# Re-routing of the buffer-reuse waits for the normalised-row store in the attention phase and for the expert accumulator `y` in the FFN phase

A Trainium2 kernel in raw Bass, reviewed for correctness before it was run.

## The reference

~~~python
import numpy as np
import jax
import jax.numpy as jnp
def _softmax(x, axis=-1):
    return jax.nn.softmax(x, axis=axis)
def _gelu(x):
    return jax.nn.gelu(x, approximate=True)
def _silu(x):
    return jax.nn.silu(x)
def _sigmoid(x):
    return jax.nn.sigmoid(x)
def _layernorm(x, axis=-1, eps=1e-05):
    m = jnp.mean(x, axis=axis, keepdims=True)
    v = jnp.var(x, axis=axis, keepdims=True)
    return (x - m) / jnp.sqrt(v + eps)
def _scatter_add(tgt, idx, src, axis=0):
    return tgt.at[idx].add(src)
def _segment_sum(src, seg, n):
    return jax.ops.segment_sum(src, seg, n)
kernel_name = 'mk_flamingo_gated_d1_seqx_r2_f8ad22'
def setup_inputs(seed: int=0):
    np.random.seed(seed)
    _w = jnp.asarray
    def _rec_inputs():
        import jax
        import jax.numpy as jnp
        _rk = jax.random.key(seed)
        x = 7.22e-05 + 1 * jax.random.normal(jax.random.fold_in(_rk, 1), (2, 2048, 512), jnp.float32)
        _lenS = 2048 - jax.random.randint(jax.random.fold_in(_rk, 7), (2,), 0, max(1, 2048 // 4) + 1, jnp.int32)
        _lenS2 = 77 - jax.random.randint(jax.random.fold_in(_rk, 8), (2,), 0, max(1, 77 // 4) + 1, jnp.int32)
        _ctx_1024P = jax.random.normal(jax.random.fold_in(_rk, 11), (2, 16, 512), jnp.float32)
        _ctx_1024c = jax.random.dirichlet(jax.random.fold_in(_rk, 511), 0.3 * jnp.ones((16,), jnp.float32), (2, 77))
        _ctx_1024t = jnp.einsum('bsk,bkd->bsd', _ctx_1024c, _ctx_1024P)
        _ctx_1024t = _ctx_1024t * jax.lax.rsqrt(jnp.mean(jnp.square(_ctx_1024t)) + 1e-12) * 0.953939
        ctx_1024 = -1.52775e-05 + 0.999936 * (_ctx_1024t + 0.3 * jax.random.normal(jax.random.fold_in(_rk, 611), (2, 77, 512), jnp.float32))
        _g = jax.random.normal(jax.random.fold_in(_rk, 9001), (2, 1), jnp.float32)
        _g = jnp.sign(_g) * jnp.maximum(jnp.abs(_g), 1.0) + (_g == 0) * 1.0
        g_xattn = _g[0]
        g_ffn = _g[1]
        return (x, ctx_1024, g_xattn, g_ffn)
    x, ctx_1024, g_xattn, g_ffn = _rec_inputs()
    def _L0_xattn_setup():
        import jax, jax.numpy as jnp
        import numpy as np
        HIDDEN = 512
        key = jax.random.key(seed)
        ks = jax.random.split(key, 8)
        s = 1.0 / np.sqrt(HIDDEN)
        return {'query': jax.random.normal(ks[0], (8, 512, HIDDEN), dtype=jnp.float32), 'ref': jax.random.normal(ks[1], (8, 2048, HIDDEN), dtype=jnp.float32), 'Wq': jax.random.normal(ks[2], (HIDDEN, HIDDEN), dtype=jnp.float32) * s, 'bq': jax.random.normal(ks[3], (HIDDEN,), dtype=jnp.float32) * s, 'Wk': jax.random.normal(ks[4], (HIDDEN, HIDDEN), dtype=jnp.float32) * s, 'bk': jax.random.normal(ks[5], (HIDDEN,), dtype=jnp.float32) * s, 'Wv': jax.random.normal(ks[6], (HIDDEN, HIDDEN), dtype=jnp.float32) * s, 'bv': jax.random.normal(ks[7], (HIDDEN,), dtype=jnp.float32) * s}
    _L0_xattn_all = _L0_xattn_setup()
    _L0_xattn_in = {k: v for k, v in _L0_xattn_all.items() if k in ('Wq', 'bq', 'Wk', 'bk', 'Wv', 'bv')}
    del _L0_xattn_all
    def _L0_ffn_setup():
        import jax, jax.numpy as jnp
        import numpy as np
        NUM_EXPERTS = 8
        TOP_K = 2
        CAPACITY_FACTOR = 1.25
        key = jax.random.key(seed)
        k1, k2, k3, k4, k5 = jax.random.split(key, 5)
        B, S, H, I, E = (4, 1024, 512, 2048, NUM_EXPERTS)
        return {'hidden_states': jax.random.normal(k1, (B, S, H), dtype=jnp.float32), 'router_gate': jax.random.normal(k2, (H, E), dtype=jnp.float32) * 0.02, 'gate_w': jax.random.normal(k3, (E, H, I), dtype=jnp.float32) * 0.02, 'up_w': jax.random.normal(k4, (E, H, I), dtype=jnp.float32) * 0.02, 'down_w': jax.random.normal(k5, (E, I, H), dtype=jnp.float32) * 0.02}
    _L0_ffn_all = _L0_ffn_setup()
    _L0_ffn_in = {k: v for k, v in _L0_ffn_all.items() if k in ('router_gate', 'gate_w', 'up_w', 'down_w')}
    del _L0_ffn_all
    return {'x': x, 'ctx_1024': ctx_1024, 'g_xattn': g_xattn, 'g_ffn': g_ffn, 'L0_xattn_Wq': _L0_xattn_in['Wq'], 'L0_xattn_bq': _L0_xattn_in['bq'], 'L0_xattn_Wk': _L0_xattn_in['Wk'], 'L0_xattn_bk': _L0_xattn_in['bk'], 'L0_xattn_Wv': _L0_xattn_in['Wv'], 'L0_xattn_bv': _L0_xattn_in['bv'], 'L0_ffn_router_gate': _L0_ffn_in['router_gate'], 'L0_ffn_gate_w': _L0_ffn_in['gate_w'], 'L0_ffn_up_w': _L0_ffn_in['up_w'], 'L0_ffn_down_w': _L0_ffn_in['down_w']}
def reference(x, ctx_1024, g_xattn, g_ffn, L0_xattn_Wq, L0_xattn_bq, L0_xattn_Wk, L0_xattn_bk, L0_xattn_Wv, L0_xattn_bv, L0_ffn_router_gate, L0_ffn_gate_w, L0_ffn_up_w, L0_ffn_down_w):
    import jax
    import jax.numpy as jnp
    def _L0_xattn_ref(query, ref, Wq, bq, Wk, bk, Wv, bv):
        import jax, jax.numpy as jnp
        import numpy as np
        HIDDEN = 512
        norm_fact = 1.0 / np.sqrt(HIDDEN).astype(np.float32)
        Q = query @ Wq + bq
        K = ref @ Wk + bk
        V = ref @ Wv + bv
        scores = jnp.einsum('bqh,bkh->bqk', Q, K)
        attn = jax.nn.softmax(scores, axis=-1) * norm_fact
        return jnp.einsum('bqk,bkh->bqh', attn, V)
    def _L0_ffn_ref(hidden_states, router_gate, gate_w, up_w, down_w):
        import jax, jax.numpy as jnp
        import numpy as np
        NUM_EXPERTS = 8
        TOP_K = 2
        CAPACITY_FACTOR = 1.25
        B, S, H = hidden_states.shape
        E = router_gate.shape[1]
        K = TOP_K
        x = hidden_states.reshape(-1, H)
        T = x.shape[0]
        cap = int(CAPACITY_FACTOR * ((T * K + E - 1) // E))
        probs = jax.nn.softmax(x @ router_gate, axis=-1)
        topw, topi = jax.lax.top_k(probs, K)
        topw = topw / (topw.sum(-1, keepdims=True) + 1e-09)
        gates = jnp.zeros((T, E), x.dtype).at[jnp.arange(T)[:, None], topi].set(topw)
        top_g, tok_idx = jax.lax.top_k(gates.T, cap)
        xe = x[tok_idx]
        h = jax.nn.silu(jnp.einsum('ech,ehi->eci', xe, gate_w)) * jnp.einsum('ech,ehi->eci', xe, up_w)
        ye = jnp.einsum('eci,eih->ech', h, down_w) * top_g[..., None]
        out = jnp.zeros_like(x).at[tok_idx.reshape(-1)].add(ye.reshape(-1, H))
        return out.reshape(B, S, H)
    x = x + jnp.tanh(g_xattn[0]) * _L0_xattn_ref(_layernorm(x, axis=-1), ctx_1024, L0_xattn_Wq, L0_xattn_bq, L0_xattn_Wk, L0_xattn_bk, L0_xattn_Wv, L0_xattn_bv)
    x = x + jnp.tanh(g_ffn[0]) * _L0_ffn_ref(_layernorm(x, axis=-1), L0_ffn_router_gate, L0_ffn_gate_w, L0_ffn_up_w, L0_ffn_down_w)
    return x
_drawn_inputs = setup_inputs
def setup_inputs(seed=0):
    import zlib
    import numpy as np
    out = dict(_drawn_inputs(seed))
    spreads = {}
    factors = {'L0_xattn_bq': 23.304, 'L0_xattn_bk': 64.0, 'L0_xattn_bv': 34.303}
    for name, (base, spread) in spreads.items():
        noise = np.random.default_rng([zlib.crc32(name.encode()), seed]).standard_normal(out[name].shape)
        drawn = base * np.exp(spread * noise) if base else spread * noise
        out[name] = jnp.asarray(drawn.astype(out[name].dtype))
    for name, factor in factors.items():
        out[name] = (out[name] * factor).astype(out[name].dtype)
    return out
~~~

## The kernel before

This version passed the check below.

Parts that the change does not touch are left out, as marked.

~~~python
import concourse.bass as bass
from concourse import mybir
from contextlib import ExitStack
f32 = mybir.dt.float32
f32r = mybir.dt.float32r
bf16 = mybir.dt.bfloat16
i32 = mybir.dt.int32
ALU = mybir.AluOpType
ACT = mybir.ActivationFunctionType
AX = mybir.AxisListType
P = 128
B, S, H = 2, 2048, 512
T = B * S
KV = 77
E = 8
TOPK = 2
I = 2048
CAP = int(1.25 * ((T * TOPK + E - 1) // E))
HC = H // P
NT = T // P
GT = 4
NG = NT // GT
ST = CAP // P
DROPPED = 1 << 20
EPS = 1e-5
IC = 256
NI = IC // P
NCH = I // IC
BLOCKS = [(0, 512), (512, 512), (1024, 256)]
UNITS = NI * len(BLOCKS)
XPREP = 3
def flamingo_layer(nc, x, ctx_in, g_xattn, g_ffn, Wq, bq, Wk, bk, Wv, bv, router, gate_w, up_w, down_w, out):
    xn2_rows = nc.dram_tensor("xn2_rows", (T, H), f32, kind="Internal").ap()
# ... lines 34 to 39 left out
    with whole:
        def keeper(ctx):
            def sb(name, shape, dt=f32):
                return ctx.enter_context(nc.sbuf_tensor(name, shape, dt))
            def pb(name, shape, dt=f32):
                return ctx.enter_context(nc.psum_tensor(name, shape, dt))
            def sem(name):
                return ctx.enter_context(nc.semaphore(name))
# ... lines 48 to 50 left out
        def wait_alone(eng, s, value):
            name = {nc.gpsimd.engine: "pool", nc.vector.engine: "dve", nc.tensor.engine: "pe"}[eng.engine]
            eng.wait_ge(s, value)
            eng.sem_inc(waited[name], 1)
        ident = sb("ident", [P, P])
        ffn_tanh = sb("ffn_tanh", [P, 1])
# ... lines 57 to 72 left out
        with ExitStack() as ctx:
# ... lines 74 to 102 left out
            KT = sb("KT", [P, HC, B * KV])
# ... lines 104 to 124 left out
            stats2_done, mv2_done, rstd2_done = sem("stats2_done"), sem("mv2_done"), sem("rstd2_done")
            shift2_done = sem("shift2_done")
            xn_ready, xn_transposed, xnT_ready = sem("xn_ready"), sem("xn_transposed"), sem("xnT_ready")
            scores_done, negmax_done, exp_done = sem("scores_done"), sem("negmax_done"), sem("exp_done")
            ex_transposed, exT_ready, rsum_done = sem("ex_transposed"), sem("exT_ready"), sem("rsum_done")
            attn_done, x1_done = sem("attn_done"), sem("x1_done")
            xn2_ready, xn2_transposed, xn2T_ready = sem("xn2_ready"), sem("xn2_transposed"), sem("xn2T_ready")
            logits_done = sem("logits_done")
            x1_stored = [sem(f"x1_stored{n}") for n in range(2)]
            xn2_stored = [sem(f"xn2_stored{n}") for n in range(2)]
            block = ctx.enter_context(nc.Block())
            @block.sync
            def _(sp):
                sp.dma_start(ctx_s[:, :, :], ctx_in.rearrange("b k h -> k b h")).then_inc(small_in, 16)
                for n, v in enumerate((bq, bk, bv)):
                    sp.dma_start(bias_s[:, n, :], row(v)).then_inc(small_in, 16)
                sp.dma_start(g_s[:, 0:1], row(g_xattn).to_broadcast([P, 1])).then_inc(g_in, 16)
                sp.dma_start(g_s[:, 1:2], row(g_ffn).to_broadcast([P, 1])).then_inc(g_in, 16)
                sp.dma_start(xg[0][:, :, :], x_v[:, 0:GT, :]).then_inc(x_in[0], 16)
                sp.dma_start(Wk_s[:, :, :], Wk.rearrange("(k p) n -> p k n", p=P)).then_inc(k_in, 16)
                sp.dma_start(Wq_s[:, :, :], Wq.rearrange("(k p) n -> p k n", p=P)).then_inc(q_in, 16)
                sp.dma_start(Wv_s[:, :, :], Wv.rearrange("(k p) n -> p k n", p=P)).then_inc(v_in, 16)
                sp.dma_start(R_s[:, :, :], router.rearrange("(k p) n -> p k n", p=P)).then_inc(router_in, 16)
                sp.dma_start(xg[1][:, :, :], x_v[:, GT:2 * GT, :]).then_inc(x_in[1], 16)
                sp.dma_start(out[T:T + CAP, :].rearrange("(p a) h -> p (a h)", p=P),
                             x.rearrange("b s h -> (b s) h")[0:CAP, :].rearrange("(p a) h -> p (a h)", p=P))\
                  .then_inc(trash_filled, 16)
                with sp.Fori(1, NG // 2) as i:
                    for n in range(2):
                        sp.wait_ge(x1_stored[n], i * 16)
                        sp.wait_ge(xn2_ready, i * (2 * GT) + (n - 1) * GT)
                        sp.dma_start(xg[n][:, :, :], x_v[:, bass.ds(i * (2 * GT) + n * GT, GT), :])\
                          .then_inc(x_in[n], 16)
                for n in range(2):
                    load_chunk(sp, 0, n, n)
                sp.wait_ge(trash_filled, 16)
                for n in range(2):
                    sp.wait_ge(x1_stored[n], 16 * (NG // 2))
                    sp.wait_ge(xn2_stored[n], 16 * (NG // 2))
            @block.gpsimd
            def _(pool):
                pool.memset(ident[:, :], 0.0).then_inc(ident_zero, 1)
                pool.memset(half[:, :], -0.5).then_inc(half_ready, 1)
                pool.memset(ones[:, :], 1.0).then_inc(ones_ready, 1)
                pool.wait_ge(ident_zero, 1)
                pool.affine_select(out=ident[:, :], in_=ident[:, :], compare_op=ALU.not_equal, fill=1.0,
                                   base=0, pattern=[[-1, P]], channel_multiplier=1).then_inc(ident_ready, 1)
                pool.wait_ge(half_ready, 1)
                with pool.Fori(0, NG) as g:
                    wait_alone(pool, mv_done, g * GT + GT)
                    pool.tensor_scalar(veps[:, :], mv[:, :, 1], EPS, None, ALU.add).then_inc(veps_done, 1)
                    pool.wait_ge(veps_done, g + 1)
                    pool.tensor_tensor(rstd[:, :], veps[:, :], half[:, :], ALU.pow).then_inc(rstd_done, 1)
                    wait_alone(pool, mv2_done, g * GT + GT)
                    pool.tensor_scalar(veps2[:, :], mv2[:, :, 1], EPS, None, ALU.add).then_inc(veps2_done, 1)
                    pool.wait_ge(veps2_done, g + 1)
                    pool.tensor_tensor(rstd2[:, :], veps2[:, :], half[:, :], ALU.pow).then_inc(rstd2_done, 1)
                    pool.tensor_scalar(negmean2[:, :], mv2[:, :, 0], -1.0, None, ALU.mult).then_inc(rstd2_done, 1)
                    wait_alone(pool, rstd2_done, g * 2 + 2)
                    pool.tensor_tensor(shift2[:, :], negmean2[:, :], rstd2[:, :], ALU.mult).then_inc(shift2_done, 1)
            @block.vector
            def _(dve):
# ... lines 187 to 189 left out
                def group(i, n):
# ... lines 191 to 203 left out
                    dve.wait_ge(scores_done, t0 + GT)
                    nc.vector.tensor_reduce(negmax[:, :], sc[n][:, :, 0:KV], AX.X, ALU.max, negate=True)\
                      .then_inc(negmax_done, 1)
                    dve.wait_ge(exp_done, t0 + GT)
# ... lines 208 to 223 left out
            def _(act):
                act.wait_ge(g_in, 32)
                nc.scalar.activation(g_s[:, 0:1], g_s[:, 0:1], ACT.Tanh).then_inc(tanh_done, 1)
                nc.scalar.activation(ffn_tanh[:, :], g_s[:, 1:2], ACT.Tanh)
                pre = [0]
                def evacuate(dst, src, scale=None):
                    pre[0] += 1
                    act.wait_ge(pre_pe, pre[0])
                    if scale is None:
                        nc.scalar.activation(dst, src, ACT.Copy).then_inc(pre_act, 1)
                    else:
                        nc.scalar.activation(dst, src, ACT.Copy, scale=scale).then_inc(pre_act, 1)
                for b in range(B):
                    evacuate(ctxT[:, :, b * KV:(b + 1) * KV], tp[b][:, :, 0:KV])
                evacuate(bqT[:, :], tp[0][:, 0, 0:HC])
                for d in range(HC):
                    evacuate(KT[:, d, :], tp[(d + 1) % 2][:, 0:2, :].rearrange("p a n -> p (a n)")[:, 0:B * KV])
                evacuate(bqK[:, :], tp[1][0:1, 0:2, :].rearrange("p a n -> p (a n)")[:, 0:B * KV])
                for d in range(HC):
                    evacuate(WqT[:, d, :], tp[d % 2][:, :, :].rearrange("p a n -> p (a n)"))
                for d in range(HC):
                    evacuate(A_s[:, d, :], tp[d % 2][:, 0:2, :].rearrange("p a n -> p (a n)")[:, 0:B * KV])
                act.wait_ge(v_scale_ready, 1)
                for b in range(B):
                    evacuate(V_s[:, b, :], tp[b][0:KV, :, :].rearrange("p a n -> p (a n)"), v_scale[0:KV, :])
                def group(i, n):
                    t0 = i * (2 * GT) + n * GT
                    g1 = i * 2 + n + 1
                    for j in range(GT):
                        act.wait_ge(xn_transposed, t0 + (j + 1))
                        nc.scalar.activation(xnT[:, j, :, :], tp[j % 2][:, :, :], ACT.Copy).then_inc(xnT_ready, 1)
                    act.wait_ge(negmax_done, g1)
                    for j in range(GT):
                        nc.scalar.activation(ex[:, j, :], sc[n][:, j, 0:KV], ACT.Exp, bias=negmax[:, j:j + 1],
                                             scale=1.0, accum_out=esum[:, j:j + 1]).then_inc(exp_done, 1)
                    act.wait_ge(ex_transposed, t0 + GT)
                    nc.scalar.activation(exT[:, :, :], ep[0:KV, :, :], ACT.Copy).then_inc(exT_ready, 1)
                    act.wait_ge(shift2_done, g1)
                    act.wait_ge(xn2_stored[n], i * 16)
                    for j in range(GT):
                        nc.scalar.activation(xn2[n][:, j, :], xg[n][:, j, :], ACT.Identity,
                                             bias=shift2[:, j:j + 1], scale=rstd2[:, j:j + 1]).then_inc(xn2_ready, 1)
                    act.wait_ge(x1_done, t0 + GT)
                    act.dma_start(out_v[:, bass.ds(t0, GT), :], xg[n][:, :, :]).then_inc(x1_stored[n], 16)
                    for j in range(GT):
                        act.wait_ge(xn2_transposed, t0 + (j + 1))
                        nc.scalar.activation(xn2T[:, j, :, :], tp[j % 2][:, :, :], ACT.Copy).then_inc(xn2T_ready, 1)
                    act.wait_ge(xn2_ready, t0 + GT)
                    act.dma_start(xn2_v[:, bass.ds(t0, GT), :], xn2[n][:, :, :]).then_inc(xn2_stored[n], 16)
                with act.Fori(0, NG // 2) as i:
                    for n in range(2):
                        group(i, n)
            @block.tensor
            def _(pe):
                pe.wait_ge(ident_ready, 1)
                pe.wait_ge(ones_ready, 1)
                pe.wait_ge(small_in, 16 * 4)
                done = [0]
                def bank_free(last_reader):
                    if last_reader > 0:
                        pe.wait_ge(pre_act, last_reader)
                def flat(n):
                    return tp[n][:, :, :].rearrange("p a n -> p (a n)")
                def ended(last):
                    last.then_inc(pre_pe, 1)
                    done[0] += 1
                for b in range(B):
                    for k in range(HC):
                        last = nc.tensor.transpose(tp[b][:, k, 0:KV], ctx_s[:, b, k * P:(k + 1) * P],
# ... lines 293 to 388 left out
        with ExitStack() as ctx:
            sb, pb, sem = keeper(ctx)
            TE = [P, NT, E]
# ... lines 392 to 454 left out
            N_CONSTS = 11
            BITS = 30
# ... lines 457 to 476 left out
            @block.scalar
            def _(act):
                act.wait_ge(exp_in, 1)
                nc.scalar.activation(prob[:, :, :], shifted[:, :, :], ACT.Exp).then_inc(exp_out, 1)
            @block.vector
            def _(dve):
# ... lines 483 to 490 left out
                lg = logits[:, :, 0:E]
                then(nc.vector.tensor_reduce(tmax[:, :], lg, AX.X, ALU.max))
                nc.vector.tensor_tensor(shifted[:, :, :], lg, over_e(tmax[:, :]), ALU.subtract).then_inc(exp_in, 1)
                dve.wait_ge(exp_out, 1)
# ... lines 495 to 497 left out
                def top(values, best, hot_one):
                    then(nc.vector.tensor_reduce(best, values, AX.X, ALU.max))
                    then(nc.vector.tensor_tensor(tie[:, :, :], values, over_e(best), ALU.is_equal))
                    then(nc.vector.tensor_tensor(tie[:, :, :], tie[:, :, :], order[:, :].unsqueeze(1).to_broadcast(TE), ALU.mult))
                    then(nc.vector.tensor_reduce(pick[:, :], tie[:, :, :], AX.X, ALU.max))
                    then(nc.vector.tensor_tensor(hot_one, tie[:, :, :], over_e(pick[:, :]), ALU.is_equal))
                top(prob[:, :, :], top1[:, :], first_hot[:, :, :])
# ... lines 505 to 521 left out
                then(nc.vector.tensor_scalar(kept[:, :, :], gates[:, :, :], 0.0, None, ALU.is_gt))
                dve.sem_inc(kept_ready, 1)
                dve.wait_ge(counted, 1)
                then(nc.vector.tensor_reduce(counts[:, :], totals[:, :, :], AX.X, ALU.add))
                then(nc.vector.tensor_reduce(most[:, :], counts[:, :], AX.X, ALU.max))
                then(nc.vector.tensor_scalar(crowded[:, :], most[:, :], float(CAP), None, ALU.is_gt))
                dve.sem_inc(crowded_ready, 1)
                is_crowded = dve.value_load(crowded[0:1, 0:1], min_val=0, max_val=1)
                dve.nop()
                with dve.If(is_crowded == 1):
# ... lines 532 to 535 left out
                    with dve.Fori(0, BITS) as r:
# ... lines 537 to 542 left out
                        dve.wait_ge(step, at + 2)
                        dve.sem_inc(trial_ready, 1)
                        dve.wait_ge(trial_counted, r + 1)
                        nc.vector.tensor_reduce(reached[:, :], totals[:, :, :], AX.X, ALU.add).then_inc(step, 1)
# ... lines 547 to 557 left out
                    then(nc.vector.tensor_copy(kept[:, :, :], above[:, :, :]))
                    dve.sem_inc(trial_ready, 1)
                    dve.wait_ge(trial_counted, BITS + 1)
                    then(nc.vector.tensor_reduce(n_above[:, :], totals[:, :, :], AX.X, ALU.add))
# ... lines 562 to 565 left out
                    then(nc.vector.tensor_copy(kept[:, :, :], level[:, :, :]))
                    dve.sem_inc(trial_ready, 1)
                    dve.wait_ge(trial_counted, BITS + 2)
                    running(pos[:, :, :], totals[:, :, :])
# ... lines 570 to 572 left out
                    then(nc.vector.tensor_tensor(kept[:, :, :], above[:, :, :], level[:, :, :], ALU.add))
                    dve.sem_inc(trial_ready, 1)
                    dve.wait_ge(trial_counted, BITS + 3)
                    end_of_search = chain[0]
                with dve.Else():
                    dve.sem_inc(step, end_of_search - (base - 2))
                dve.nop()
                running(pos[:, :, :], totals[:, :, :])
# ... lines 581 to 590 left out
                def mark(e):
# ... lines 592 to 604 left out
                    then(nc.vector.tensor_copy(facts[n][:, :, :, 3], in_tile[:, :, :]))
                    dve.sem_inc(hot_ready, 1)
                def read(e):
                    n = e % 2
# ... lines 609 to 647 left out
        with ExitStack() as ctx:
            sb, pb, sem = keeper(ctx)
            wg_hd = [sb(f"wg_hd{n}", [P, HC, IC], f32r) for n in range(2)]
            wg_rs = [sb(f"wg_rs{n}", [P, HC, IC], f32r) for n in range(2)]
            wu_hd = [sb(f"wu_hd{n}", [P, HC, IC], f32r) for n in range(2)]
            wu_rs = [sb(f"wu_rs{n}", [P, HC, IC], f32r) for n in range(2)]
            wd_hd = [sb(f"wd_hd{n}", [P, NI, H], f32r) for n in range(2)]
            wd_rs = [sb(f"wd_rs{n}", [P, NI, H], f32r) for n in range(2)]
            xT_hd = [sb(f"xT_hd{n}", [P, HC, CAP], f32r) for n in range(2)]
            xT_rs = [sb(f"xT_rs{n}", [P, HC, CAP], f32r) for n in range(2)]
            xrow = [sb(f"xrow{n}", [P, H]) for n in range(XPREP)]
            h_hd = sb("h_hd", [P, NI, CAP], f32r)
            h_rs = sb("h_rs", [P, NI, CAP], f32r)
            silu = [sb(f"silu{n}", [P, 512]) for n in range(2)]
            hfull = [sb(f"hfull{n}", [P, 512]) for n in range(2)]
            y = sb("y", [P, ST, H])
            gate_now = sb("gate_now", [P, ST])
            gather_now = sb("gather_now", [P, XPREP], i32)
            scatter_now = sb("scatter_now", [P, ST], i32)
            heads = (wg_hd, wu_hd, wd_hd)
            rests = (wg_rs, wu_rs, wd_rs)
            pg = [pb(f"pg{n}", [P, 512]) for n in range(2)]
            pu = [pb(f"pu{n}", [P, 512]) for n in range(2)]
            py = [pb(f"py{n}", [P, H]) for n in range(2)]
            px = [pb(f"px{n}", [P, HC, P]) for n in range(2)]
            w_head_done, w_split = sem("w_head_done"), sem("w_split")
            row_in = [sem(f"row_in{n}") for n in range(XPREP)]
            row_transposed, xT_head_done, xT_split = sem("row_transposed"), sem("xT_head_done"), sem("xT_split")
            gate_done, up_done = sem("gate_done"), sem("up_done")
            silu_done, hfull_done, h_head_done, h_split = sem("silu_done"), sem("hfull_done"), sem("h_head_done"), sem("h_split")
            down_done, y_added, y_gated, y_scattered = sem("down_done"), sem("y_added"), sem("y_gated"), sem("y_scattered")
            gate_copied, index_copied = sem("gate_copied"), sem("index_copied")
            block = ctx.enter_context(nc.Block())
            PAIRS = NCH // 2
            XE = PAIRS * XPREP
            def row_buffer(t):
                return (t - ST) % XPREP
            def row_count(t):
                return 16 * sum(row_buffer(u) == row_buffer(t) for u in range(t + 1))
            FIRST = [row_count(ST - XPREP + j) for j in range(XPREP)]
            def first_tile(k):
                return (k * 5) // 2
            UNIT = [(c0, w, it) for c0, w in BLOCKS for it in range(NI)]
            @block.sync
            def _(sp):
                with sp.Fori(1, PAIRS) as k:
                    for n in range(2):
                        sp.wait_ge(w_split, k * 6 + (n * 3 - 3))
                        load_chunk(sp, 0, k * 2 + n, n)
                with sp.Fori(1, E) as e:
                    with sp.Fori(0, PAIRS) as k:
                        for n in range(2):
                            sp.wait_ge(w_split, e * (PAIRS * 6) + k * 6 + (n * 3 - 3))
                            load_chunk(sp, e, k * 2 + n, n)
                sp.wait_ge(w_split, 3 * (E * NCH - 1))
                load_chunk(sp, E - 1, NCH - 1, 0)
            @block.gpsimd
            def _(pool):
                gather_flat = gather_row[:, :, :].rearrange("p e t -> p (e t)")
                scatter_flat = scatter_row[:, :, :].rearrange("p e t -> p (e t)")
                for t in range(ST):
                    if t >= XPREP:
                        pool.wait_ge(row_transposed, t - XPREP + 1)
                    pool.indirect_dma_start(xrow[row_buffer(t)][:, :], None, xn2_rows,
                                            bass.IndirectOffsetOnAxis(ap=gather_row[:, 0, t:t + 1], axis=0))\
                        .then_inc(row_in[row_buffer(t)], 16)
                with pool.Fori(0, E) as e:
                    with pool.Fori(0, PAIRS) as k:
                        for j in range(XPREP):
                            pool.wait_ge(row_transposed, e * XE + k * XPREP + (ST + j - XPREP + 1))
                            pool.tensor_copy(gather_now[:, j:j + 1],
                                             gather_flat[:, bass.ds(e * ST + first_tile(k) + (ST + j), 1)])\
                                .then_inc(index_copied, 1)
                            wait_alone(pool, index_copied, e * (XE + 1) + k * XPREP + (j + 1))
                            pool.indirect_dma_start(xrow[j][:, :], None, xn2_rows,
                                                    bass.IndirectOffsetOnAxis(ap=gather_now[:, j:j + 1], axis=0))\
                                .then_inc(row_in[j], 16)
                    pool.tensor_copy(scatter_now[:, :], scatter_flat[:, bass.ds(e * ST, ST)]).then_inc(index_copied, 1)
                    pool.wait_ge(index_copied, e * (XE + 1) + (XE + 1))
                    for t in range(ST):
                        wait_alone(pool, y_gated, e * ST + (t + 1))
                        pool.indirect_dma_start(out, bass.IndirectOffsetOnAxis(ap=scatter_now[:, t:t + 1], axis=0),
                                                y[:, t, :], None, compute_op=ALU.add).then_inc(y_scattered, 16)
                    pool.wait_ge(y_scattered, e * (ST * 16) + ST * 16)
            @block.scalar
            def _(act):
                def split_weights(n, c, loaded):
                    act.wait_ge(w_loaded[n][c], loaded)
                    nc.scalar.activation(heads[c][n][:, :, :].rearrange("p a b -> p (a b)"), w_raw[n][c][:, :],
                                         ACT.Copy).then_inc(w_head_done, 1)
                def head_of_rows(par, t, bank, number):
                    act.wait_ge(row_transposed, number)
                    nc.scalar.activation(xT_hd[par][:, :, bass.ds(t * P, P)], px[bank][:, :, :], ACT.Copy)\
                      .then_inc(xT_head_done, 1)
                for c in range(3):
                    split_weights(0, c, 16)
                for t in range(ST):
                    head_of_rows(0, t, t % 2, t + 1)
                with act.Fori(0, E // 2) as p:
                    for par in range(2):
                        e = p * 2 + par
                        with act.Fori(0, PAIRS) as k:
                            m = e * PAIRS + k
                            for w in range(2):
                                u0 = m * (2 * UNITS) + w * UNITS
                                for q, (c0, width, it) in enumerate(UNIT):
                                    b = q % 2
                                    act.wait_ge(gate_done, u0 + (q + 1))
                                    nc.scalar.activation(silu[b][:, 0:width], pg[b][:, 0:width], ACT.Silu)\
                                      .then_inc(silu_done, 1)
                                    act.wait_ge(hfull_done, u0 + (q + 1))
                                    nc.scalar.activation(h_hd[:, it, c0:c0 + width], hfull[b][:, 0:width], ACT.Copy)\
                                      .then_inc(h_head_done, 1)
                                    if q < 3:
                                        split_weights(1 - w, q, m * 16 + (16 + 16 * w))
                                    elif w == 0:
                                        head_of_rows(1 - par, first_tile(k) + (q - 3), (q - 3) % 2,
                                                     m * XPREP + (ST + q - 2))
                        nc.scalar.activation(gate_now[:, :], slot_gate[:, bass.ds(e, 1), :].rearrange("p a t -> p (a t)"),
                                             ACT.Copy).then_inc(gate_copied, 1)
                        act.wait_ge(gate_copied, e + 1)
                        for t in range(ST):
                            act.wait_ge(y_added, e * (NCH * ST) + ((NCH - 1) * ST + t + 1))
                            nc.scalar.activation(y[:, t, :], y[:, t, :], ACT.Copy, scale=gate_now[:, t:t + 1])\
                              .then_inc(y_gated, 1)
            @block.vector
            def _(dve):
                def rest_of_weights(n, c, number):
                    dve.wait_ge(w_head_done, number)
                    nc.vector.tensor_tensor(rests[c][n][:, :, :].rearrange("p a b -> p (a b)"), w_raw[n][c][:, :],
                                            heads[c][n][:, :, :].rearrange("p a b -> p (a b)").bitcast(f32),
                                            ALU.subtract).then_inc(w_split, 1)
                def rest_of_rows(par, t, bank, number):
                    dve.wait_ge(xT_head_done, number)
                    nc.vector.tensor_tensor(xT_rs[par][:, :, bass.ds(t * P, P)], px[bank][:, :, :],
                                            xT_hd[par][:, :, bass.ds(t * P, P)].bitcast(f32), ALU.subtract)\
                      .then_inc(xT_split, 1)
                for c in range(3):
                    rest_of_weights(0, c, c + 1)
                for t in range(ST):
                    rest_of_rows(0, t, t % 2, t + 1)
                with dve.Fori(0, E // 2) as p:
                    for par in range(2):
                        e = p * 2 + par
                        with dve.Fori(0, PAIRS) as k:
                            m = e * PAIRS + k
                            for w in range(2):
                                u0 = m * (2 * UNITS) + w * UNITS
                                y0 = m * (2 * ST) + w * ST
                                for q, (c0, width, it) in enumerate(UNIT):
                                    b = q % 2
                                    dve.wait_ge(up_done, u0 + (q + 1))
                                    dve.wait_ge(silu_done, u0 + (q + 1))
                                    nc.vector.tensor_tensor(hfull[b][:, 0:width], silu[b][:, 0:width], pu[b][:, 0:width],
                                                            ALU.mult).then_inc(hfull_done, 1)
                                    dve.wait_ge(h_head_done, u0 + (q + 1))
                                    nc.vector.tensor_tensor(h_rs[:, it, c0:c0 + width], hfull[b][:, 0:width],
                                                            h_hd[:, it, c0:c0 + width].bitcast(f32), ALU.subtract)\
                                      .then_inc(h_split, 1)
                                    if q < 3:
                                        rest_of_weights(1 - w, q, m * 6 + (3 * w + 4 + q))
                                    elif w == 0:
                                        rest_of_rows(1 - par, first_tile(k) + (q - 3), (q - 3) % 2,
                                                     m * XPREP + (ST + q - 2))
                                def add_up(t):
                                    dve.wait_ge(down_done, y0 + (t + 1))
                                    nc.vector.tensor_tensor(y[:, t, :], py[t % 2][:, :], y[:, t, :], ALU.add)\
                                      .then_inc(y_added, 1)
                                if w == 0:
                                    dve.nop()
                                    with dve.If(k == 0):
                                        dve.wait_ge(y_scattered, e * (ST * 16))
                                        for t in range(ST):
                                            dve.wait_ge(down_done, y0 + (t + 1))
                                            nc.vector.tensor_copy(y[:, t, :], py[t % 2][:, :]).then_inc(y_added, 1)
                                    with dve.Else():
                                        for t in range(ST):
                                            add_up(t)
                                    dve.nop()
                                else:
                                    for t in range(ST):
                                        add_up(t)
            @block.tensor
            def _(pe):
                def transpose_rows(j, bank):
                    for k in range(HC):
                        last = nc.tensor.transpose(px[bank][:, k, :], xrow[j][:, k * P:(k + 1) * P], ident[:, :])
                    last.then_inc(row_transposed, 1)
                def three_passes(dst, pairs):
                    last = None
                    for n, ((lhd, lrs), (rhd, rrs)) in enumerate(pairs):
                        nc.tensor.matmul(dst, lhd, rhd, start=(n == 0), stop=False)
                        nc.tensor.matmul(dst, lhd, rrs, start=False, stop=False)
                        last = nc.tensor.matmul(dst, lrs, rhd, start=False, stop=(n == len(pairs) - 1))
                    return last
                for t in range(ST):
                    pe.wait_ge(row_in[row_buffer(t)], row_count(t))
                    if t >= 2:
                        pe.wait_ge(xT_split, t - 1)
                    transpose_rows(row_buffer(t), t % 2)
                with pe.Fori(0, E // 2) as p:
                    for par in range(2):
                        e = p * 2 + par
                        wait_alone(pe, xT_split, e * XE + ST)
                        with pe.Fori(0, PAIRS) as k:
                            m = e * PAIRS + k
                            for w in range(2):
                                u0 = m * (2 * UNITS) + w * UNITS
                                y0 = m * (2 * ST) + w * ST
                                pe.wait_ge(w_split, m * 6 + (3 * w + 3))
                                for q, (c0, width, it) in enumerate(UNIT):
                                    b = q % 2
                                    if q >= 2:
                                        pe.wait_ge(hfull_done, u0 + (q - 1))
                                    ic = slice(it * P, (it + 1) * P)
                                    for (hd, rs), dst, s in (((wg_hd, wg_rs), pg, gate_done), ((wu_hd, wu_rs), pu, up_done)):
                                        three_passes(dst[b][:, 0:width],
                                                     [((hd[w][:, c, ic], rs[w][:, c, ic]),
                                                       (xT_hd[par][:, c, c0:c0 + width], xT_rs[par][:, c, c0:c0 + width]))
                                                      for c in range(HC)]).then_inc(s, 1)
                                    if w == 0 and q >= 3:
                                        j = q - 3
                                        pe.wait_ge(row_in[j], m * 16 + (FIRST[j] + 16))
                                        if j != 1:
                                            pe.wait_ge(xT_split, m * XPREP + (ST + j // 2))
                                        transpose_rows(j, j % 2)
                                for t in range(ST):
                                    if t * P in (c0 for c0, _ in BLOCKS):
                                        ready = [n for n, (c0, _) in enumerate(BLOCKS) if c0 == t * P][0]
                                        pe.wait_ge(h_split, u0 + (ready + 1) * NI)
                                    pe.wait_ge(y_added, y0 + (max(t - 1, 0)))
                                    sl = slice(t * P, (t + 1) * P)
                                    three_passes(py[t % 2][:, :],
                                                 [((h_hd[:, it, sl], h_rs[:, it, sl]), (wd_hd[w][:, it, :], wd_rs[w][:, it, :]))
                                                  for it in range(NI)]).then_inc(down_done, 1)
_INS = ['x', 'ctx_1024', 'g_xattn', 'g_ffn', 'L0_xattn_Wq', 'L0_xattn_bq', 'L0_xattn_Wk', 'L0_xattn_bk',
        'L0_xattn_Wv', 'L0_xattn_bv', 'L0_ffn_router_gate', 'L0_ffn_gate_w', 'L0_ffn_up_w', 'L0_ffn_down_w']
def kernel(**inputs):
    import numpy as _np
    import concourse.bacc as _bacc
    from concourse import mybir as _mybir
    from concourse.bass_utils import run_bass_kernel_spmd as _run
    nc = _bacc.Bacc("TRN2", target_bir_lowering=False, num_devices=1)
    arrays, args = {}, []
    for name in _INS:
        a = _np.ascontiguousarray(inputs[name])
        arrays[f"in_{name}_dram"] = a
        args.append(nc.dram_tensor(f"in_{name}_dram", a.shape, _mybir.dt.from_np(a.dtype), kind="ExternalInput").ap())
    args.append(nc.dram_tensor("out_dram", (T + CAP, H), _mybir.dt.float32, kind="ExternalOutput").ap())
    flamingo_layer(nc, *args)
    r = _run(nc, [arrays], core_ids=[0])
    return r.results[0]["out_dram"][:T].reshape(B, S, H)
~~~

## The change

The change moves the wait that protects `xn2[n]` off the scalar engine. The sync engine now holds back the next load of `xg[n]` until the previous store of `xn2[n]` has landed, and the scalar engine inherits that order through the data it consumes. In the expert phase the vector engine stops watching the scatter DMAs' semaphore directly and instead waits on `y_free`, which Pool raises once it has seen all of an expert's scatters land. `y_free` and `y_added` both start from one, so the first waits on them ask for a real increment.

~~~diff
--- before.py
+++ after.py
@@ -151,8 +151,9 @@
                   .then_inc(trash_filled, 16)
                 with sp.Fori(1, NG // 2) as i:
                     for n in range(2):
                         sp.wait_ge(x1_stored[n], i * 16)
+                        sp.wait_ge(xn2_stored[n], i * 16)
                         sp.wait_ge(xn2_ready, i * (2 * GT) + (n - 1) * GT)
                         sp.dma_start(xg[n][:, :, :], x_v[:, bass.ds(i * (2 * GT) + n * GT, GT), :])\
                           .then_inc(x_in[n], 16)
                 for n in range(2):
@@ -258,9 +259,8 @@
                                              scale=1.0, accum_out=esum[:, j:j + 1]).then_inc(exp_done, 1)
                     act.wait_ge(ex_transposed, t0 + GT)
                     nc.scalar.activation(exT[:, :, :], ep[0:KV, :, :], ACT.Copy).then_inc(exT_ready, 1)
                     act.wait_ge(shift2_done, g1)
-                    act.wait_ge(xn2_stored[n], i * 16)
                     for j in range(GT):
                         nc.scalar.activation(xn2[n][:, j, :], xg[n][:, j, :], ACT.Identity,
                                              bias=shift2[:, j:j + 1], scale=rstd2[:, j:j + 1]).then_inc(xn2_ready, 1)
                     act.wait_ge(x1_done, t0 + GT)
@@ -676,8 +676,9 @@
             gate_done, up_done = sem("gate_done"), sem("up_done")
             silu_done, hfull_done, h_head_done, h_split = sem("silu_done"), sem("hfull_done"), sem("h_head_done"), sem("h_split")
             down_done, y_added, y_gated, y_scattered = sem("down_done"), sem("y_added"), sem("y_gated"), sem("y_scattered")
             gate_copied, index_copied = sem("gate_copied"), sem("index_copied")
+            y_free = sem("y_free")
             block = ctx.enter_context(nc.Block())
             PAIRS = NCH // 2
             XE = PAIRS * XPREP
             def row_buffer(t):
@@ -710,8 +711,9 @@
                         pool.wait_ge(row_transposed, t - XPREP + 1)
                     pool.indirect_dma_start(xrow[row_buffer(t)][:, :], None, xn2_rows,
                                             bass.IndirectOffsetOnAxis(ap=gather_row[:, 0, t:t + 1], axis=0))\
                         .then_inc(row_in[row_buffer(t)], 16)
+                pool.sem_inc(y_free, 1)
                 with pool.Fori(0, E) as e:
                     with pool.Fori(0, PAIRS) as k:
                         for j in range(XPREP):
                             pool.wait_ge(row_transposed, e * XE + k * XPREP + (ST + j - XPREP + 1))
@@ -728,8 +730,9 @@
                         wait_alone(pool, y_gated, e * ST + (t + 1))
                         pool.indirect_dma_start(out, bass.IndirectOffsetOnAxis(ap=scatter_now[:, t:t + 1], axis=0),
                                                 y[:, t, :], None, compute_op=ALU.add).then_inc(y_scattered, 16)
                     pool.wait_ge(y_scattered, e * (ST * 16) + ST * 16)
+                    pool.sem_inc(y_free, 1)
             @block.scalar
             def _(act):
                 def split_weights(n, c, loaded):
                     act.wait_ge(w_loaded[n][c], loaded)
@@ -766,9 +769,9 @@
                         nc.scalar.activation(gate_now[:, :], slot_gate[:, bass.ds(e, 1), :].rearrange("p a t -> p (a t)"),
                                              ACT.Copy).then_inc(gate_copied, 1)
                         act.wait_ge(gate_copied, e + 1)
                         for t in range(ST):
-                            act.wait_ge(y_added, e * (NCH * ST) + ((NCH - 1) * ST + t + 1))
+                            act.wait_ge(y_added, e * (NCH * ST) + ((NCH - 1) * ST + t + 2))
                             nc.scalar.activation(y[:, t, :], y[:, t, :], ACT.Copy, scale=gate_now[:, t:t + 1])\
                               .then_inc(y_gated, 1)
             @block.vector
             def _(dve):
@@ -781,8 +784,9 @@
                     dve.wait_ge(xT_head_done, number)
                     nc.vector.tensor_tensor(xT_rs[par][:, :, bass.ds(t * P, P)], px[bank][:, :, :],
                                             xT_hd[par][:, :, bass.ds(t * P, P)].bitcast(f32), ALU.subtract)\
                       .then_inc(xT_split, 1)
+                dve.sem_inc(y_added, 1)
                 for c in range(3):
                     rest_of_weights(0, c, c + 1)
                 for t in range(ST):
                     rest_of_rows(0, t, t % 2, t + 1)
@@ -815,9 +819,9 @@
                                       .then_inc(y_added, 1)
                                 if w == 0:
                                     dve.nop()
                                     with dve.If(k == 0):
-                                        dve.wait_ge(y_scattered, e * (ST * 16))
+                                        dve.wait_ge(y_free, e + 1)
                                         for t in range(ST):
                                             dve.wait_ge(down_done, y0 + (t + 1))
                                             nc.vector.tensor_copy(y[:, t, :], py[t % 2][:, :]).then_inc(y_added, 1)
                                     with dve.Else():
@@ -874,9 +878,9 @@
                                 for t in range(ST):
                                     if t * P in (c0 for c0, _ in BLOCKS):
                                         ready = [n for n, (c0, _) in enumerate(BLOCKS) if c0 == t * P][0]
                                         pe.wait_ge(h_split, u0 + (ready + 1) * NI)
-                                    pe.wait_ge(y_added, y0 + (max(t - 1, 0)))
+                                    pe.wait_ge(y_added, y0 + max(t, 1))
                                     sl = slice(t * P, (t + 1) * P)
                                     three_passes(py[t % 2][:, :],
                                                  [((h_hd[:, it, sl], h_rs[:, it, sl]), (wd_hd[w][:, it, :], wd_rs[w][:, it, :]))
                                                   for it in range(NI)]).then_inc(down_done, 1)
~~~

## The check

The check is the build for the chip, then a run in the instruction-level simulator with its race detector on. The run must end, and the outputs must be finite and agree with the reference within bounds. The ways it can end:

A. it passes
B. a data race: two accesses to the same memory (SBUF, PSUM or DRAM) that nothing orders, a PSUM bank conflict among them
C. a semaphore race: a wait that different increments can meet, or an increment or clear that is not ordered with a wait and can change what the wait sees
D. deadlock or hang: instructions wait on each other for ever, whether the build finds the cycle, the simulator stops, or the run times out
E. NaN or inf turns up in an output or on the way
F. wrong values: finite, but they differ from the reference by more than the check allows
G. a read of memory that was never written or still holds another tile's data, or an access out of bounds
H. the build refuses the kernel: no space, an operand or instruction that the hardware rules do not allow, or a check of the builder such as low-precision accumulation
I. the chip stops the program with an error

## The review, before the run

Constants: NG = 8, so there are 4 double trips. CAP = 1280, ST = 10, NCH = 8, PAIRS = 4, E = 8.

**`xn2[n]` reuse (least trusted place).** The scalar engine rewrites `xn2[n]` in trip i, while the store of trip i-1 reads it by DMA. The direct wait is gone, so the order must come through other engines.
- The sync engine now runs `sp.wait_ge(xn2_stored[n], i * 16)` and only then issues the load of `xg[n]`, which raises `x_in[n]`.
- The vector engine needs that load for its statistics. `xn`, the PE transposes and `xn_transposed` follow from it.
- The scalar group opens with `act.wait_ge(xn_transposed, t0 + (j + 1))`, before any write of `xn2[n]`.

The chain covers i = 1, 2, 3, matching `sp.Fori(1, NG // 2)`; trip 0 has no earlier store. The vector lines that wait on `x_in` are not shown, but nothing could read `xg[n]` correctly without that wait. `x1_stored[n]` is already handled this way, with only the sync engine waiting on it.

PE reads of the old `xn2[n]` are closed by the scalar engine's own `act.wait_ge(xn2_transposed, ...)` in the previous trip.

**`xn2_stored[n]` as a semaphore.** The store of trip i is issued downstream of the sync wait for i*16. At most one store per semaphore is therefore in flight, and no later store can help meet an earlier wait. The final wait for 64 remains.

**Deadlock in the attention phase.** The load for group g+2 now needs the `xn2` store of group g. The scalar engine issues that store at the end of group g, after its `xn2T` copies and before it starts g+1. Those copies need only group g's data, and g+1 uses the other `xg` buffer. There is no cycle, only a later prefetch.

**`y_free` counts.** There is one increment before Pool's expert loop and one after each `pool.wait_ge(y_scattered, e * (ST * 16) + ST * 16)`. Before expert e may overwrite `y`, the value must be 1 + e, and the code has `dve.wait_ge(y_free, e + 1)`. Expert 0 needs 1; expert 7 needs 8; the final value is 9. Increment e+2 depends on the gating of expert e, which follows that expert's vector wait, so Pool cannot run ahead and satisfy a wait early.

**`y` ordering.** The scalar write of `y` raises `y_gated`, Pool waits on it, the scatter reads `y`, `y_scattered` rises, Pool waits, `y_free` rises, and the vector engine copies. Pool's increment follows a semaphore wait, not an unfinished instruction, so it is a true completion signal.

**First `y_free`.** It comes after the ten opening gathers, which need up to seven row transposes. Those need the vector preamble's `rest_of_rows`, which runs before any `y_free` wait. No cycle exists.

**`y_added` offset.** `dve.sem_inc(y_added, 1)` is the first vector instruction of the block, so it precedes every other increment, and all of them come from that one engine.
- PE: the old threshold was y0 + max(t-1, 0). Adding one gives y0 + max(t, 1), as written. At t = 0 and 1 all adds of the previous chunk are done. At t = 2 one add of this chunk has freed `py[0]`. At t = 9 eight adds are done, so t = 7 has released `py[1]`.
- Scalar: t + 1 becomes t + 2. For e = 0, t = 0 the wait is 72, meaning 71 adds, the first of the last chunk.

These are the only two waiters on `y_added`, and both moved. `y_scattered` is now waited on by Pool alone.

**Early increments against clears at the phase start.** `w_head_done` and `row_in` are already raised at once in this block, so an increment early in the block is not new.

**Unchanged.** Shapes, dtypes, PSUM use, indices and arithmetic are untouched, so numerics and the build should behave as before. One more semaphore is small against the 256 on the core, of which some are reserved.

Chances: A 93%, B 3%, C 2%, D 1%, E 0.2%, F 0.3%, G 0.2%, H 0.2%, I 0.1%.

Forecast: A.

## The result

The version passed the check.

## Which parts matter

Each of these was run through the same check:

- the change without its part at lines 732 to 770 (from `@block.scalar`) of the kernel before: failed with a data race ("RaceCondition: Single-core race (core 0) / READ(y) without proper synchronization with prior op WRITE(y) which is Activation instruction #320, but this READ is only synchronized with Activation instructions through #318. / Prior Instruction I-2118 : ACT Activation wait:S[y_added]>=R[Activation_tmp_2115] out=[dt.float32@y_set:[[5120, 128], [1, 512]]] in=[dt.float32@y_set:[[5120, 128], [1, 512]], 0, dt.float32@gate_now_set:[[10, 128], [1, 1]], 0] func=ActivationFunctionType.Copy  update:S[y_gated]++1")
- the change without its part at lines 819 to 878 (from `dve.wait_ge(y_scattered, e * (ST * 16))`) of the kernel before: failed with a data race ("PsumBankConflict: PSUM bank conflict (core 0): DVE READ(py0) and the earlier PE WRITE(py0) both use PSUM bank 4, partitions 0-31, and nothing orders them: the earlier instruction is PE instruction #1158 and engine DVE is only synchronized with PE instructions through #1146. Two engines may not access one 2048-byte PSUM bank within the same 32-partition quadrant at the same time, reads included and whether or not their bytes overlap (here partitions 0-127 on PE and 0-127 on DVE): the bank is one single-ported RAM per partition and the hardware does not ar")

## Why

The change re-bases one counter, `y_added`, gives the vector engine a new one, `y_free`, in place of `y_scattered`, and moves one wait. Each threshold agrees with the increments it counts.

**`y_added`, read by PE.** The vector engine now opens the block with `dve.sem_inc(y_added, 1)`, so the value is one plus the number of finished adds. PE waits for `y0 + max(t, 1)`. At t = 2 that is two in the first chunk: the seed plus the first copy out of `py[0]`. At t = 9 eight adds are done, so t = 7 has released `py[1]`.

A run kept the seed but restored the old PE wait, and the old vector wait on `y_scattered` with it. It failed with a PSUM bank conflict: a vector read of `py0` against a PE write of `py0`. Under the old threshold, t = 2 of the first chunk needs only one, and the seed alone supplies it. One tile's down projection is six matmuls (NI = 2, three passes). The gap between #1146 and #1158 is therefore two tiles, which is PE refilling the same bank too soon.

**`y_added`, read by the scalar engine.** Gating tile t waits for `(NCH - 1) * ST + t + 2`. For expert 0, t = 0 that is 72: the seed plus 71 adds, the last being the final chunk's add into `y[:, 0, :]`.

A run kept the old `t + 1` and also dropped the per-expert `pool.sem_inc(y_free, 1)`. It failed with a race on `y` against Activation #320. Count the shown scalar instructions from one, DMA starts included and waits and loop control left out:
- the first phase has 20 before its groups and 8 × 19 in them;
- the second phase has 1;
- the expert block has 13, then 4 × 33, before `gate_now`.

That makes #318 the last `h_hd` copy of expert 0, #319 the `gate_now` copy and #320 the gating of tile 0. The vector engine knows #318 through `h_head_done`. The unordered read is therefore its final `add_up(0)`, since the scatter of that tile waits for `y_gated`.

**`y_free`.** Its value is 1 before expert 0. It becomes e + 2 after expert e, once `pool.wait_ge(y_scattered, e * (ST * 16) + ST * 16)` has passed. The vector engine asks for `e + 1` before it overwrites `y`. For e ≥ 1 that value exists only when every scatter of expert e - 1 has landed, and each scatter waited for `y_gated`.

Waiting for `e` instead would let the seed alone meet expert 1's wait (not run). Without the per-expert increment, expert 1 would wait for 2 for ever. The run that lacked it stopped on the race first, so it does not show this.

**`xn2[n]`.** The scalar engine no longer waits for the old store. The sync engine does, with `sp.wait_ge(xn2_stored[n], i * 16)`, before it reloads `xg[n]`. The new rows pass through normalisation and PE transposes. The scalar engine meets `act.wait_ge(xn_transposed, t0 + (j + 1))` before it writes `xn2[n]` again.

The sync loop covers i = 1 to 3, and trip 0 has no earlier store. The new wait adds no cycle: the store of a group is issued at the end of that group and depends on no later load. Dropping the new sync wait would leave that reuse with no order from the old store (not run).

**Not settled.** No run removed the `xn2_stored` move, the opening `y_free` increment or the `y_added` seed on its own. Each failing run dropped two edits at once. The first error matches the threshold edit in both, but the `y_free` edits were never the reported cause.

## On a chip

All three new increments are bare `sem_inc` instructions, and the Trainium skill's page "PSUM — Partial Sum Buffer" says that an increment carried by a sequencer-only instruction does not show that earlier engine work has finished. By the code none of them relies on that: the per-expert `pool.sem_inc(y_free, 1)` follows a wait on the scatters' own semaphore, and the seeds announce no work. Nothing shown is a run on a chip, so the cost of the later `xg[n]` prefetch is also open.

## The review in hindsight

The forecast was right. The deciding step was the count of `y_added`: "Adding one gives y0 + max(t, 1), as written", checked at t = 0, 1, 2 and 9, together with "the wait is 72, meaning 71 adds". The two runs with parts left out each put one of these thresholds back, and their first errors fit it: once a conflict on `py0` and once a race on `y`.

The check that PE and the scalar engine are "the only two waiters on `y_added`, and both moved" is one the seed needs, since each run that left one of them at its old value failed.

The review placed its least trust in the `xn2[n]` chain. It closed that chain by following load, normalisation, transpose and `xn_transposed`, which agrees with the pass, but no run tested it alone. The arithmetic that the two failing runs tested was in the expert phase.

## What to carry to other kernels

When a semaphore is given a starting increment, list every wait on it and raise each by the same amount. Here, leaving a waiter at its old value let that engine run one step early, and the run failed on a PSUM bank or on a shared buffer. Check a raised threshold at the first trip, where the seed alone can satisfy an old wait, and at the last chunk, where the final add must be included. When a sequencer-only instruction signals that work has finished, look for the completion wait or an explicit drain before it.
